# A change to a kernel

A Trainium2 kernel in raw Bass. Each change is traced through the code before it is run; then its result is given, and at the end why.

## The inputs

From the reference program:

~~~python
kernel_name = 'mk_adj_preln_d1_adj_r2_a1c786'
_drawn_inputs = setup_inputs
def setup_inputs(seed: int=0):
    np.random.seed(seed)
    _w = jnp.asarray
    def _rec_inputs():
        import jax
        import jax.numpy as jnp
        _gk = jax.random.key(seed)
        x = -0.0005207 + 1.001 * jax.random.normal(jax.random.fold_in(_gk, 1), (8, 1024, 64), jnp.float32)
        _a = jax.random.bernoulli(jax.random.fold_in(_gk, 2), 0.0078125, (8, 1024, 1024))
        adj = _a.astype(jnp.int32)
        return (x, adj)
    x, adj = _rec_inputs()
    def _L0_gnn_setup():
        import jax, jax.numpy as jnp
        import numpy as np
        B, M, D, H, NBT = (128, 128, 64, 8, 5)
        NEG_SLOPE = 0.2
        key = jax.random.key(seed)
        ks = jax.random.split(key, 10)
        s = 1.0 / np.sqrt(D)
        sp = 1.0 / np.sqrt(D * H)
        return {'atom_embeddings': jax.random.normal(ks[0], (B, M, D), dtype=jnp.float32), 'edges': jax.random.randint(ks[1], (B, M, M), 0, NBT, dtype=jnp.int32), 'Wq': jax.random.normal(ks[2], (D, D * H), dtype=jnp.float32) * s, 'bq': jnp.zeros((D * H,), dtype=jnp.float32), 'Wk': jax.random.normal(ks[3], (D, D * H), dtype=jnp.float32) * s, 'bk': jnp.zeros((D * H,), dtype=jnp.float32), 'Wv': jax.random.normal(ks[4], (D, D * H), dtype=jnp.float32) * s, 'bv': jnp.zeros((D * H,), dtype=jnp.float32), 'edge_bias': jax.random.normal(ks[5], (NBT, H), dtype=jnp.float32) * 0.1, 'Wp': jax.random.normal(ks[6], (D * H, D), dtype=jnp.float32) * sp, 'bp': jnp.zeros((D,), dtype=jnp.float32)}
    _L0_gnn_all = _L0_gnn_setup()
    _L0_gnn_in = {k: v for k, v in _L0_gnn_all.items() if k in ('Wq', 'bq', 'Wk', 'bk', 'Wv', 'bv', 'edge_bias', 'Wp', 'bp')}
    del _L0_gnn_all
    return {'x': x, 'adj': adj, 'L0_gnn_Wq': _L0_gnn_in['Wq'], 'L0_gnn_bq': _L0_gnn_in['bq'], 'L0_gnn_Wk': _L0_gnn_in['Wk'], 'L0_gnn_bk': _L0_gnn_in['bk'], 'L0_gnn_Wv': _L0_gnn_in['Wv'], 'L0_gnn_bv': _L0_gnn_in['bv'], 'L0_gnn_edge_bias': _L0_gnn_in['edge_bias'], 'L0_gnn_Wp': _L0_gnn_in['Wp'], 'L0_gnn_bp': _L0_gnn_in['bp']}
def setup_inputs(seed=0):
    import zlib
    import numpy as np
    out = dict(_drawn_inputs(seed))
    spreads = {'L0_gnn_bq': (0.0, 0.8),
     'L0_gnn_bk': (0.0, 0.8),
     'L0_gnn_bv': (0.0, 0.1),
     'L0_gnn_bp': (0.0, 0.1)}
    factors = {'L0_gnn_edge_bias': 6.929}
    for name, (base, spread) in spreads.items():
        noise = np.random.default_rng([zlib.crc32(name.encode()), seed]).standard_normal(out[name].shape)
        drawn = base * np.exp(spread * noise) if base else spread * noise
        out[name] = jnp.asarray(drawn.astype(out[name].dtype))
    for name, factor in factors.items():
        out[name] = (out[name] * factor).astype(out[name].dtype)
    return out
~~~

## The kernel

This version passes the check below. Parts that the changes do not touch are left out, as marked.

~~~python
from contextlib import ExitStack
import concourse.bass as bass
from concourse import mybir
ALU = mybir.AluOpType
ACT = mybir.ActivationFunctionType
AX_X = mybir.AxisListType.X
F32 = mybir.dt.float32
F32R = mybir.dt.float32r
BF16 = mybir.dt.bfloat16
I32 = mybir.dt.int32
P = 128
NEG = -(2.0 ** 100)
LEAST = -3.0e38
LEAST_KEPT = -(2.0 ** 90)
EPS = 1e-5
def preln_graph_attention(nc, x, adj, Wq, bq, Wk, bk, Wv, bv, edge_bias, Wp, bp, out):
    B, M, D = x.shape
    H = edge_bias.shape[1]
    assert (D, H, M, B % 2) == (64, 8, 1024, 0)
    TILES = B * M // P
    TPG = M // P
    MT = TPG // 2
    BLK = MT * P
    PAIRS = H // 2
    QSCALE = 1.0 / 8.0
    GQ = 16
    GPT = P // GQ
    CAP = 32
    SLOTS = TPG * CAP
    PPG = 4 * TPG
    RING = 8
    PARTS = ((0, 8), (8, 32), (32, 64))
    LOAD, CONV, TURN_A, COUNT, USED, RANK, VAL, ONEHOT = 0, 4, 5, 6, 7, 8, 9, 9
    MASK, MASK_OUT, TFILL, QFILL, BETA, COLSUM, VEC = 10, 14, 13, 9, 6, 18, 22
    SCORE, A_LINE, Y, TURN, PV, X_ADD, PROJ, NORM, SUM, OUT = 17, 19, 20, 21, 22, 24, 27, 28, 30, 31
    K0 = 32
    x_tiles = x.rearrange("b (t p) d -> p (b t) d", p=P)
    x_blocks = x.rearrange("b (k t p) d -> (b k) p t d", p=P, t=MT)
    out_blocks = out.rearrange("b (k t p) d -> (b k) p t d", p=P, t=MT)
    adj_tiles = adj.rearrange("b (t p) n -> (b t) p n", p=P)
    with ExitStack() as ctx, ExitStack() as prep, ExitStack() as fast:
        def sb(name, shape, dt=F32, stack=ctx):
            return stack.enter_context(nc.sbuf_tensor(name, shape, dt))
        def sem(name):
            return ctx.enter_context(nc.semaphore(name))
        ident = sb("ident", [P, P])
        q_bias = sb("q_bias", [P, H])
        u_rep = sb("u_rep", [P, 2, H, GQ], F32R)
        head_const = sb("head_const", [P, H])
        out_const = sb("out_const", [P, D])
        kind_bias = sb("kind_bias", [P, 5, H])
        flag_col = sb("flag_col", [P, 1])
        flag_top = sb("flag_top", [1, 1])
        other_kinds = sb("other_kinds", [1, 1], I32)
        x_all = sb("x_all", [P, TILES, D], F32, prep)
        x_sq = sb("x_sq", [P, TILES, D], F32, prep)
        nl_rest = sb("nl_rest", [P, TILES - TPG, P], F32R, prep)
        stage = sb("stage", [P, 2 * B - 2, 4 * P], F32R, prep)
        temp = sb("temp", [P, 3712], F32, prep)
        prep.close()
        q_hi = sb("q_hi", [P, 2, 2 * GPT, P], F32R, fast)
        q_lo = sb("q_lo", [P, 2, 2 * GPT, P], F32R, fast)
        t_sb = sb("t_sb", [P, 2, GPT, TPG, CAP], F32R, fast)
        w = sb("w", [P, 2 * RING, SLOTS], F32, fast)
        ot_sb = sb("ot_sb", [P, 2, H, P], F32, fast)
# ... lines 66 to 75 stand in the diff
        adj_in = sb("adj_in", [P, 2, M], I32, fast)
        adj_bf = sb("adj_bf", [P, 2, M], BF16, fast)
# ... lines 78 to 84 stand in the diff
        g_lo = sb("g_lo", [P, H, 2, D], F32R, fast)
        w_ext = sb("w_ext", [P, H, D + 1], F32, fast)
        both_halves = sb("both_halves", [P, D], F32R, fast)
        ones_r = sb("ones_r", [P, 2], F32R, fast)
        ident_bf = sb("ident_bf", [P, P], BF16, fast)
        groups = sb("groups", [P, GPT], BF16, fast)
        lower = sb("lower", [P, P], BF16, fast)
        counts_to = sb("counts_to", [P, CAP], F32, fast)
        counts_int = sb("counts_int", [P, CAP], I32, fast)
        same_q = sb("same_q", [P, GQ], F32, fast)
        same_h = sb("same_h", [P, H], F32, fast)
        head_rows = sb("head_rows", [P, 1], F32, fast)
        zeros = sb("zeros", [P, TPG * GPT], F32, fast)
        mask_bias = sb("mask_bias", [P, 1], F32, fast)
        cnt = sb("cnt", [P, 2, TPG * GPT], F32, fast)
        used = sb("used", [P, 2, TPG * GPT], BF16, fast)
        val = sb("val", [P, 2, TPG * GPT], F32, fast)
        square_sums_adj = sb("square_sums_adj", [P, TILES], F32, fast)
        cnt_sums = sb("cnt_sums", [P, TPG], F32, fast)
        val_max = sb("val_max", [P, TPG], F32, fast)
        val_top = sb("val_top", [P, TPG], F32, fast)
        wmax = sb("wmax", [P, 2 * RING], F32, fast)
        shift_neg = sb("shift_neg", [P, 2 * RING], F32, fast)
        shift = sb("shift", [P, 2 * RING], F32, fast)
        a_bias = sb("a_bias", [P, 2 * RING], F32, fast)
        den = sb("den", [P, H], F32, fast)
        den_inv = sb("den_inv", [P, H], F32, fast)
        alone = sb("alone", [P, 1], F32, fast)
        flag_parts = sb("flag_parts", [P, 4], F32, fast)
        fast.close()
        h_twice_hi = sb("h_twice_hi", [P, 2 * M], F32R)
        h_twice_lo = sb("h_twice_lo", [P, 2 * M], F32R)
        h_all = sb("h_all", [P, M], F32R)
        vproj = sb("vproj", [P, TPG, PAIRS, 2 * D])
        d_beta = sb("d_beta", [P, 2 * H * MT * B])
        g_parts = sb("g_parts", [P, H * D], F32R)
        vp_hi = sb("vp_hi", [P, H * D], F32R)
        vp_lo = sb("vp_lo", [P, H * D], F32R)
        d_w = sb("d_w", [P, 8, M])
        d_line = sb("d_line", [P, 2, M])
        masks = sb("masks", [P, TPG, M], BF16)
        d_adj = sb("d_adj", [P, 2, M], I32)
        qt = sb("qt", [P, 2, 2, BLK], F32R)
        o_copy = sb("o_copy", [P, BLK])
        o_norm = sb("o_norm", [P, MT, 2 * D])
        kind_share = sb("kind_share", [P, M])
        exp_unused = sb("exp_unused", [P, M], BF16)
        d_x = sb("d_x", [P, 2, MT, D])
        d_wmax, d_shift_neg, d_shift, d_a_bias = (sb(f"d_small{i}", [P, 8]) for i in range(4))
        d_den = sb("d_den", [P, 2, MT, 2])
        d_den_inv = sb("d_den_inv", [P, MT * 2])
# ... lines 136 to 138 left out
        mask_store = nc.dram_tensor("mask_store", (2, GPT * (P + GQ) * SLOTS), BF16, kind="Internal").ap()
# ... lines 140 to 167 left out
        consts_ready = sem("consts_ready")
# ... lines 169 to 171 left out
        square_sums = sem("square_sums")
        var_ready = sem("var_ready")
        rstd_ready = sem("rstd_ready")
        squares_ready = sem("squares_ready")
# ... lines 176 to 198 left out
        val_ready = sem("val_ready")
# ... lines 200 to 224 left out
        y_ready = sem("y_ready")
# ... lines 226 to 243 left out
        vals_noted = sem("vals_noted")
# ... lines 245 to 247 left out
        def pair(b, s, lag):
            p = s - lag
            return p if p >= 0 and not (isinstance(b, int) and b == B - 1 and p >= PPG) else None
        def every(b, s, lag, period):
            p = pair(b, s, lag)
            return p // period if p is not None and p % period == 0 else None
        def tile(b, s, lag):
            return every(b, s, lag, 4)
        def piece(b, s, lag, count, stride=1):
            for f in range(count):
                t = tile(b, s, lag + stride * f)
                if t is not None:
                    return t, f
            return None
        def q_piece(b, s, lag):
            for i in range(4):
                y = every(b, s, lag + 2 * i, 8)
                if y is not None:
                    return y, i
            return None
        def beta_piece(b, s, lag):
            for half in range(2):
                g = every(b, s, lag + 4 * half, PPG)
                if g is not None:
                    return g, half
            return None
        def later(count, least=1):
            return not isinstance(count, int) or count >= least
# ... lines 276 to 278 left out
        def dense_programs():
            UNITS = 2 * H * MT
            A, Y, TURN, SUM, EXP = 3, 4, 5, 5, 6
            PV, DEN_INV, O_COPY, ROWS, NORM, ADD = 15, 18, 22, 24, 25, 26
# ... lines 283 to 285 left out
            BETA = 54
# ... lines 287 to 305 left out
            y_ready = sem("d_y_ready")
# ... lines 307 to 341 left out
            def beta_graph(b, k):
                if isinstance(b, int) and b == 0 and k == 0:
                    return b
                return b + 1 if k == BETA and runs(b, UNITS) else None
# ... lines 346 to 391 left out
            def dense_gpsimd(pool):
# ... lines 393 to 401 left out
                def step(b, k):
                    if runs(b, k - A):
                        u = UNITS * b + k - A
                        i = (k - A) % 8
                        if later(u, 2):
                            pool.wait_ge(y_ready, u - 1)
                        pool.wait_ge(a_bias_ready, UNITS // 2 * b + (k - A) // 2 + 1)
                        pool.nop(nofuse=True)
                        nc.gpsimd.tensor_scalar(d_line[:, i % 2, :], d_w[:, i, :], 5.0, d_a_bias[:, i:i + 1],
                                                ALU.mult, ALU.add).then_inc(a_ready, 1)
# ... lines 412 to 415 left out
                    if block_at is not None and runs(b, k - CONST):
                        half = block_at % 2
                        pool.wait_ge(x_res_in[half], 16 * (b + block_at // 2) + 16)
                        nc.gpsimd.tensor_tensor(d_x[:, half], d_x[:, half],
                                                out_const[:, :].unsqueeze(1).to_broadcast([P, MT, D]), ALU.add)\
                            .then_inc(res_added, 1)
                    p = every(k, ADD, 8)
                    if p is not None and runs(b, k - ADD):
                        half = p // PAIRS % 2
                        pool.wait_ge(o_normed, 2 * PAIRS * b + p + 1)
                        for a in range(2):
                            pool.wait_ge(res_added, added_before(b, p) + a)
                            nc.gpsimd.tensor_tensor(d_x[:, half], d_x[:, half], o_norm[:, :, D * a:D * a + D], ALU.add)\
# ... lines 429 to 440 left out
            def dense_tensor(pe):
# ... lines 442 to 494 left out
                def turn_y(b, k):
                    u = UNITS * b + k
                    pe.wait_ge(y_ready, u + 1)
# ... lines 498 to 554 left out
            def dense_scalar(act):
# ... lines 556 to 588 left out
                def sum_exp(b, k):
# ... lines 590 to 595 left out
                    act.wait_ge(y_ready, u + 1)
# ... lines 597 to 618 left out
            def dense_vector(dve):
# ... lines 620 to 625 left out
                def add_beta(g):
# ... lines 627 to 629 left out
                    for half in range(2):
# ... lines 631 to 633 left out
                        nc.vector.tensor_tensor(dst, parts[:, 0, :, t], consts, ALU.add).then_inc(beta_parts, 1)
                        dve.wait_ge(beta_parts, 2 * g + half + 1)
                        nc.vector.tensor_tensor(dst, parts[:, 1, :, t], dst, ALU.add).then_inc(beta_ready, 1)
                def q_lo_part(b, k, a):
# ... lines 638 to 640 left out
                    nc.vector.scalar_tensor_tensor(qt[D:P, k // 8 % 2, a, :], misc[rows, :], q_bias[rows, 2 * c + a:2 * c + a + 1],
                                                   qt[0:D, k // 8 % 2, a, :].bitcast(F32), ALU.add, ALU.subtract)\
                        .then_inc(q_lo, 1)
                def kind_biases(b, k, t):
                    head, share, unit_bias = k // MT % H, kind_share[:, :], d_w[:, k % 8, :]
                    n = 7 * (UNITS * b + k)
                    nc.vector.tensor_scalar(unit_bias, masks[:, t, :], 0.0, NEG, ALU.is_equal, ALU.mult)\
                        .then_inc(kind_steps, 1)
                    for i, kind in enumerate((2, 3, 4)):
                        if later(n + 2 * i, 1):
                            dve.wait_ge(kind_steps, n + 2 * i + 1 if i else n)
                        nc.vector.tensor_scalar(share, masks[:, t, :], float(kind), kind_bias[:, kind, head:head + 1],
                                                ALU.is_equal, ALU.mult).then_inc(kind_steps, 1)
                        dve.wait_ge(kind_steps, n + 2 * i + 2)
                        nc.vector.tensor_tensor(unit_bias, unit_bias, share, ALU.add).then_inc(kind_steps, 1)
                    dve.wait_ge(kind_steps, n + 7)
                def take_scores(b, k):
                    u = UNITS * b + k
                    t = MT * (k // (UNITS // 2)) % TPG + k % MT
                    if k % (UNITS // 2) < MT:
                        dve.wait_ge(masks_ready, TPG * (b + k // UNITS) + t + 1)
                    if later(u, 8):
                        dve.wait_ge(y_turned, 2 * (u - 8) + 2)
                        dve.wait_ge(den_sums, u - 7)
                    dve.wait_ge(scores_ready, u + 1)
                    kind_biases(b, k, t)
                    dve.nop(nofuse=True)
                    nc.vector.tensor_tensor_reduce(d_w[:, k % 8, :], score_banks[k % 2][:, :],
                                                   d_w[:, k % 8, :], 0.25, LEAST,
                                                   ALU.add, ALU.max, d_wmax[:, k % 8:k % 8 + 1]).then_inc(scores_taken, 1)
                def step(b, k):
# ... lines 672 to 675 left out
                    if two:
# ... lines 677 to 679 left out
                        nc.vector.scalar_tensor_tensor(d_shift_neg[:, cols], d_wmax[:, cols], -5.0, beta_two,
                                                       ALU.mult, ALU.subtract).then_inc(neg_ready, 1)
                    if runs(b, k):
                        take_scores(b, k)
                    if two:
                        dve.wait_ge(neg_ready, n + 1)
                        nc.vector.scalar_tensor_tensor(d_shift[:, cols], d_wmax[:, cols], -1.0, d_shift_neg[:, cols],
                                                       ALU.mult, ALU.min).then_inc(shift_ready, 1)
                    if runs(b, k - Y):
                        i = (k - Y) % 8
                        dve.wait_ge(a_ready, UNITS * b + k - Y + 1)
                        nc.vector.scalar_tensor_tensor(d_w[:, i, :], d_w[:, i, :], d_shift[:, i:i + 1], d_line[:, i % 2, :],
                                                       ALU.add, ALU.max).then_inc(y_ready, 1)
# ... lines 693 to 698 left out
                    if two:
                        dve.wait_ge(shift_ready, n + 1)
                        nc.vector.tensor_tensor(d_a_bias[:, cols], d_shift[:, cols], beta_two, ALU.add)\
# ... lines 702 to 716 left out
                    p = every(k, NORM, 8)
                    if p is not None and runs(b, k - NORM):
# ... lines 719 to 722 left out
                        nc.vector.tensor_tensor(o_norm[:, :, :].rearrange("p t (a d) -> p (t a) d", a=2),
                                                misc[:, :].rearrange("p (i d) -> p i d", d=D),
                                                d_den_inv[:, :].unsqueeze(2).to_broadcast([P, 2 * MT, D]), ALU.mult)\
# ... lines 726 to 740 left out
        def _(sp):
# ... lines 742 to 755 left out
            def move_masks(b, t):
                par, before = t % 2, MT * b + t // 2
                whole = mask_store[par, 0:GPT * P * SLOTS].rearrange("(g q s) -> q g s", q=P, s=SLOTS)
                own = mask_store[par].rearrange("(g r s) -> r g s", r=P + GQ, s=SLOTS)[0:GQ]
# ... lines 760 to 774 left out
            def step(b, s):
# ... lines 776 to 786 left out
                last = piece(b, s, TFILL + 1, 4)
# ... lines 788 to 816 left out
            for s in range(K0):
                step(0, s)
            with sp.Fori(0, B - 1) as b:
                for s in range(K0, K0 + PPG):
                    step(b, s)
            for s in range(K0, K0 + PPG):
                step(B - 1, s)
            sp.wait_ge(kinds_known, 1)
            with sp.If(sp.value_load(other_kinds[0:1, 0:1]) > 0):
                dense_sync(sp)
        @block.gpsimd
        def _(pool):
            nc.gpsimd.memset(ident[:, :], 0.0).then_inc(ident_zero, 1)
            pool.wait_ge(ident_zero, 1)
            nc.gpsimd.affine_select(out=ident[:, :], in_=ident[:, :], compare_op=ALU.not_equal, fill=1.0, base=0,
                                    pattern=[[-1, P]], channel_multiplier=1).then_inc(ident_ready, 1)
            nc.gpsimd.memset(ones, 1.0).then_inc(ones_ready, 1)
            nc.gpsimd.memset(lower[:, :], 1.0).then_inc(ones_ready, 1)
            nc.gpsimd.iota(counts_int[:, :], pattern=[[1, CAP]], base=1, channel_multiplier=0).then_inc(ones_ready, 1)
            pool.wait_ge(ones_ready, 3)
            nc.gpsimd.tensor_scalar(counts_to[:, :], counts_int[:, :], 1.0, 0.0, ALU.mult, ALU.add).then_inc(consts_ready, 1)
            nc.gpsimd.affine_select(out=lower[:, :], in_=lower[:, :], compare_op=ALU.is_ge, fill=0.0, base=0,
                                    pattern=[[1, P]], channel_multiplier=-1).then_inc(consts_ready, 1)
            nc.gpsimd.memset(zeros[:, :], 0.0).then_inc(consts_ready, 1)
            nc.gpsimd.memset(val_top[:, :], 0.0).then_inc(consts_ready, 1)
            nc.gpsimd.memset(mask_bias[:, :], NEG).then_inc(consts_ready, 1)
            nc.gpsimd.memset(w_ext[:, :, :], 0.0).then_inc(consts_ready, 1)
            nc.gpsimd.memset(nat_sb[:, :, :, :, D:D + 1], 1.0).then_inc(consts_ready, 1)
            pool.wait_ge(consts_ready, 7)
            nc.gpsimd.memset(w_ext[D:D + 1, :, D:D + 1], 1.0).then_inc(consts_ready, 1)
            pool.wait_ge(consts_ready, 8)
            def convert(b, t):
                n = TPG * b + t
                pool.wait_ge(adj_landed[t % 2], 16 * (MT * b + t // 2 + 1))
                if later(n, 2):
                    pool.wait_ge(cnt_done, n - 1)
                pool.nop(nofuse=True)
                nc.gpsimd.tensor_scalar(adj_bf[:, t % 2, :], adj_in[:, t % 2, :], 1.0, 0.0, ALU.mult, ALU.add)\
                    .then_inc(adj_ready, 1)
            def add_heads(b, t):
                n, row = TPG * b + t, x_res[:, t // MT % 2, t % MT, :]
                pool.wait_ge(proj_taken, 2 * n + 2)
                pool.wait_ge(vec_added, n + 1)
                for i, heads in enumerate((4, 2, 1)):
                    if i:
                        pool.wait_ge(sum_steps, 3 * n + i)
                    nc.gpsimd.tensor_tensor(o_all[:, 0:heads, :], o_all[:, 0:heads, :], o_all[:, heads:2 * heads, :], ALU.add)\
                        .then_inc(sum_steps, 1)
                pool.wait_ge(sum_steps, 3 * n + 3)
                nc.gpsimd.tensor_tensor(row, row, o_all[:, 0, :], ALU.add).then_inc(summed, 1)
# ... lines 867 to 877 stand in the diff
                if p is not None:
                    for u in range(2):
                        line(b, p, u)
                t = tile(b, s, CONV)
                if t is not None:
                    convert(b, t)
                t = tile(b, s, SUM)
                if t is not None:
                    add_heads(b, t)
                t = tile(b, s, X_ADD)
                if t is not None and t % MT == 0:
                    half, g = t // MT % 2, b + t // TPG
                    pool.wait_ge(x_res_in[half], 16 * g + 16)
                    nc.gpsimd.tensor_tensor(x_res[:, half], x_res[:, half],
                                            out_const[:, :].unsqueeze(1).to_broadcast([P, MT, D]), ALU.add)\
                        .then_inc(x_added, 1)
            for s in range(K0):
                step(0, s)
            with pool.Fori(0, B - 1) as b:
                for s in range(K0, K0 + PPG):
                    step(b, s)
            for s in range(K0, K0 + PPG):
                step(B - 1, s)
            pool.wait_ge(kinds_known, 1)
            with pool.If(pool.value_load(other_kinds[0:1, 0:1]) > 0):
                dense_gpsimd(pool)
        @block.tensor
        def _(pe):
            pe.wait_ge(weights_in, 16 * 10)
            pe.wait_ge(ident_ready, 1)
            for src, dst, c0 in ((wq_in, turn_banks[0], 0), (wk_in, turn_banks[0], 256), (wv_in, turn_banks[1], 0)):
                for c in range(PAIRS):
                    last = pe.transpose(dst[:, c0 + D * c:c0 + D * c + D], src[:, P * c:P * c + P], ident[0:D, 0:D])
            last.then_inc(w_turned, 1)
            pe.wait_ge(wT_ready, 3)
            pe.wait_ge(ones_ready, 1)
            pe.wait_ge(bias_products, PAIRS)
            both = slice(0, D), slice(D, P)
            for a, rows in enumerate(both):
                first, second = score_banks[a][:, 0:512], score_banks[a][:, 512:1024]
                for c in range(PAIRS):
                    pe.matmul(first[0:D, D * c:D * c + D], wqT[rows, c, :], wkT[rows, c, :], start=True, stop=True)
                    pe.matmul(first[0:D, 256 + c:257 + c], wqT[rows, c, :], bk_col[rows, c:c + 1], start=True, stop=True)
                    pe.matmul(second[0:D, D * c:D * c + D], wvT[rows, c, :], wp_in[rows, c, :], start=True, stop=True)
                    for dst in both:
                        pe.matmul(second[dst, 256 + c:257 + c], wkT[rows, c, :], bq_col[rows, c:c + 1],
                                  start=True, stop=True)
                sums = (o_bank, misc)[a][:, 0:PAIRS]
                pe.matmul(sums, ones[rows, :], bqk[rows, :], start=True, stop=False)
                last = pe.matmul(sums, ones[0:1, :], eb_row[:, a, :], start=False, stop=True)
# ... lines 928 to 944 left out
            def adj_bank_uses(b, s):
# ... lines 946 to 948 left out
                t = tile(b, s, COUNT)
                if t is not None:
                    yield cnt_ready, TPG * b + t + 1
                due = piece(b, s, PROJ, 2)
                if due is not None:
                    yield proj_taken, 2 * (TPG * b + due[0]) + due[1] + 1
            def q_bank_uses(b, s):
                t = tile(b, s, RANK)
                if t is not None:
                    yield val_ready, TPG * b + t + 1
                due = beta_piece(b, s, BETA)
                if due is not None:
                    yield beta_picked, 2 * (b + due[0]) + due[1] + 1
                due = q_piece(b, s, QFILL)
# ... lines 963 to 977 left out
            def scores(b, p):
# ... lines 979 to 985 left out
                for u in range(2):
                    g = 2 * i + u
                    keys = t_sb[:, t % 2, g].rearrange("p t j -> p (t j)")
                    dst = row_bank[:, SLOTS * u:SLOTS * u + SLOTS]
# ... lines 990 to 992 left out
            def turn_y(b, p):
                n = PPG * b + p
                pe.wait_ge(y_ready, 2 * n + 2)
# ... lines 996 to 1071 left out
            def step(b, s):
                p = pair(b, s, SCORE)
                if p is not None:
                    scores(b, p)
                p = pair(b, s, TURN)
                if p is not None:
                    turn_y(b, p)
                p = pair(b, s, PV)
                if p is not None:
                    weigh(b, p)
                due = piece(b, s, TFILL, 4)
                if due is not None:
                    gather_keys(b, *due)
                due = piece(b, s, MASK, 4)
                if due is not None:
                    gather_masks(b, *due)
                p = pair(b, s, SCORE)
# ... lines 1089 to 1093 left out
                t = tile(b, s, COUNT)
                if t is not None:
                    count(b, t, s)
                due = piece(b, s, PROJ, 2)
# ... lines 1098 to 1104 left out
                due = beta_piece(b, s, BETA)
# ... lines 1106 to 1116 left out
                due = q_piece(b, s, QFILL)
# ... lines 1118 to 1158 left out
        def _(act):
# ... lines 1160 to 1276 left out
            def step(b, s):
                p = pair(b, s, TURN)
                if p is not None:
                    exp(b, p)
                p = pair(b, s, PV)
                if p is not None:
                    copy_o(b, p)
                due = piece(b, s, TFILL, 4)
                if due is not None:
                    copy_keys(b, *due)
                due = piece(b, s, MASK, 4)
                if due is not None:
                    copy_masks(b, *due)
                p = pair(b, s, SCORE)
# ... lines 1291 to 1295 left out
                due = q_piece(b, s, QFILL)
# ... lines 1297 to 1304 left out
                if g is not None:
                    act.wait_ge(vec_done, b + g + 1)
                    nc.scalar.activation(vecs[:, bass.ds(D * (b + g), D)], misc[:, 0:D], ACT.Copy).then_inc(vec_ready, 1)
# ... lines 1308 to 1318 left out
        def _(dve):
            def center(i):
                t, count = slice(*PARTS[i]), PARTS[i][1] - PARTS[i][0]
                dve.wait_ge(x_in[i], 16)
                nc.vector.tensor_reduce(row_sum[:, t], x_all[:, t, :], AX_X, ALU.add).then_inc(sums_ready, 1)
                dve.wait_ge(sums_ready, i + 1)
                nc.vector.scalar_tensor_tensor(x_all[:, t, :], row_sum[:, t].unsqueeze(2).to_broadcast([P, count, D]),
                                               -1.0 / D, x_all[:, t, :], ALU.mult, ALU.add).then_inc(centered, 1)
            def variance(i):
                t = slice(*PARTS[i])
                dve.wait_ge(squares_ready, i + 1)
                nc.vector.tensor_reduce(square_sum[:, t], x_sq[:, t, :], AX_X, ALU.add).then_inc(square_sums, 1)
                dve.wait_ge(square_sums, i + 1)
                nc.vector.tensor_scalar(row_var[:, t], square_sum[:, t], 1.0 / D, EPS, ALU.mult, ALU.add)\
                    .then_inc(var_ready, 1)
            def normed(i):
# ... lines 1335 to 1338 left out
                nc.vector.scalar_tensor_tensor(x_all[:, t, :], x_all[:, t, :], 0.0,
                                               row_rstd[:, t].unsqueeze(2).to_broadcast([P, count, D]),
                                               ALU.max, ALU.mult).then_inc(h_ready, 1)
# ... lines 1342 to 1351 left out
            nc.vector.scalar_tensor_tensor(bqk, bq_col, QSCALE, bk_col, ALU.mult, ALU.mult)
            for c in range(PAIRS):
                nc.vector.tensor_scalar(wp_bv[:, c, :], wp_in[:, c, :], bv_col[:, c:c + 1], None, ALU.mult)\
# ... lines 1355 to 1358 left out
            nc.vector.tensor_reduce(same_q[:, :], ident[:, :].rearrange("p (h q) -> p q h", q=GQ), AX_X, ALU.add)
            nc.vector.tensor_reduce(same_h[:, :], ident[:, :].rearrange("p (h q) -> p h q", q=GQ), AX_X, ALU.add)\
                .then_inc(flag_steps, 1)
            nc.vector.tensor_copy(ident_bf[:, :], ident[:, :])
            nc.vector.tensor_tensor(both_halves[:, :], ident[:, 0:D], ident[:, D:P], ALU.add)
            nc.vector.tensor_scalar(ones_r[:, :], ident[:, 0:2], 0.0, 1.0, ALU.mult, ALU.add)
# ... lines 1365 to 1371 left out
            for a in range(2):
                first, second = score_banks[a][:, 0:512], score_banks[a][:, 512:1024]
                for rows in both:
                    for z in range(2):
                        g_hi_part, g_lo_part = (part[rows].rearrange("p (c a) z d -> p a z c d", a=2)[:, a, z]
                                                for part in (g_hi, g_lo))
                        nc.vector.scalar_tensor_tensor(g_lo_part, first[0:D, 0:256].rearrange("p (c d) -> p c d", d=D),
                                                       QSCALE, g_hi_part.bitcast(F32), ALU.mult, ALU.subtract)
                    u_hi, u_lo = (u_rep[rows, k].rearrange("p (c a) q -> p a c q", a=2)[:, a] for k in range(2))
                    nc.vector.scalar_tensor_tensor(u_lo, first[0:D, 256:260].unsqueeze(2).to_broadcast([D, PAIRS, GQ]),
                                                   QSCALE, u_hi.bitcast(F32), ALU.mult, ALU.subtract).then_inc(folded, 1)
                nc.vector.tensor_scalar(q_bias[:, :].rearrange("p (c a) -> p a c", a=2)[:, a],
                                        second[:, 256:260], QSCALE, None, ALU.mult)
# ... lines 1385 to 1387 left out
            for rows in both:
                nc.vector.tensor_reduce(w_sum[rows, :], w_ext[0:D, :, 0:D].rearrange("p h d -> p d h"), AX_X, ALU.add)\
                    .then_inc(flag_steps, 1)
            dve.wait_ge(flag_steps, 5)
            nc.vector.tensor_tensor(same_h[:, :], same_h[:, :], head_const[:, :], ALU.mult).then_inc(w_sum_ready, 1)
            dve.wait_ge(w_sum_ready, 1)
            nc.vector.tensor_reduce(head_rows[:, :], same_h[:, :], AX_X, ALU.add).then_inc(consts_done, 1)
# ... lines 1395 to 1404 left out
            def take_counts(b, t):
                n = TPG * b + t
                dve.wait_ge(cnt_done, n + 1)
                dve.nop(nofuse=True)
                nc.vector.tensor_tensor_reduce(cnt[:, t % 2, :], adj_bank[:, 0:TPG * GPT], zeros[:, :], 1.0, 0.0,
                                               ALU.add, ALU.add, cnt_sums[:, t % TPG:t % TPG + 1]).then_inc(cnt_ready, 1)
# ... lines 1411 to 1413 left out
                if later(n, 2):
                    dve.wait_ge(rank_done, n - 1)
                nc.vector.tensor_scalar(used[:, t % 2, :], cnt[:, t % 2, :], 1.0, None, ALU.min).then_inc(used_ready, 1)
            def take_ranks(b, t):
                n = TPG * b + t
                dve.wait_ge(rank_done, n + 1)
                if later(n, 2):
                    dve.wait_ge(onehot_ready, 4 * n - 4)
                dve.nop(nofuse=True)
                nc.vector.tensor_tensor_reduce(val[:, t % 2, :], q_bank[:, 0:TPG * GPT], used[:, t % 2, :], 1.0, 0.0,
                                               ALU.mult, ALU.max, val_max[:, t % TPG:t % TPG + 1]).then_inc(val_ready, 1)
            def low_q(b, y, c):
                for a in range(2):
                    head, n = 2 * c + a, 4 * b + y
                    dve.wait_ge(q_hi_ready, 8 * n + 2 * c + 2)
                    nc.vector.scalar_tensor_tensor(q_lo[:, y % 2, :, GQ * head:GQ * head + GQ],
                                                   misc[:, 256 * a:256 * a + 256].rearrange("p (g q) -> p g q", q=GQ),
                                                   q_bias[:, head:head + 1],
                                                   q_hi[:, y % 2, :, GQ * head:GQ * head + GQ].bitcast(F32),
                                                   ALU.add, ALU.subtract).then_inc(q_lo_ready, 1)
            def pick_beta(b, g, half):
                n = b + g
                dve.wait_ge(beta_done, 2 * n + half + 1)
                nc.vector.scalar_tensor_tensor(beta_pick[:, half], misc[:, :].rearrange("p (g q) -> p g q", q=GQ),
                                               head_rows[:, :], same_q[:, :].unsqueeze(1).to_broadcast([P, CAP, GQ]),
                                               ALU.add, ALU.mult).then_inc(beta_picked, 1)
                dve.wait_ge(beta_picked, 2 * n + half + 1)
                nc.vector.tensor_reduce(beta[:, bass.ds(2 * PPG * b + 2 * PPG * g + CAP * half, CAP)],
                                        beta_pick[:, half], AX_X, ALU.add).then_inc(beta_ready, 1)
            def take_scores(b, p, u):
                n, t, i = PPG * b + p, p // 4, slot(p, u)
                if u == 0:
                    if p % 4 == 0:
                        dve.wait_ge(mask_in[t % 2], 16 * H * (MT * b + t // 2 + 1))
                    if later(n, RING):
                        dve.wait_ge(y_turned, n - RING + 1)
                    dve.wait_ge(scores_ready, n + 1)
                dve.nop(nofuse=True)
                nc.vector.tensor_tensor_reduce(w[:, i, :], row_bank[:, SLOTS * u:SLOTS * u + SLOTS],
                                               mask_rows[:, t % 2, p % 4 * 2 + u, :], 0.25, LEAST_KEPT,
                                               ALU.add, ALU.max, wmax[:, i:i + 1]).then_inc(scores_taken, 1)
            def mark(b, t, f):
                n, cols = TPG * b + t, 2 * GPT
                if f == 0:
                    dve.wait_ge(val_ready, n + 1)
                if later(n, 2):
                    dve.wait_ge(mask_filled, 4 * n - 8 + f + 1)
                    dve.wait_ge(t_filled, 4 * n - 8 + f + 1)
                nc.vector.tensor_tensor(onehot[:, t % 2, 2 * f:2 * f + 2].rearrange("p t g j -> p (t g) j"),
                                        val[:, t % 2, cols * f:cols * f + cols].unsqueeze(2).to_broadcast([P, cols, CAP]),
# ... lines 1464 to 1485 stand in the diff
                    if t % TPG == TPG - 1:
# ... lines 1487 to 1502 stand in the diff
                    cols = slice(slot(p - 1, 0), slot(p - 1, 0) + 4)
                    beta_four = beta[:, bass.ds(2 * PPG * b + 2 * p - 2, 4)]
                    if p % PPG == 1:
                        dve.wait_ge(beta_ready, 2 * (b + p // PPG) + 2)
                    dve.wait_ge(scores_taken, 2 * (PPG * b + p) + 2)
                    nc.vector.scalar_tensor_tensor(shift_neg[:, cols], wmax[:, cols], -5.0, beta_four,
                                                   ALU.mult, ALU.subtract).then_inc(neg_ready, 1)
                due = piece(b, s, ONEHOT, 4)
                if due is not None:
                    mark(b, *due)
                if four:
# ... lines 1514 to 1522 stand in the diff
                if isinstance(b, int) and b == B - 1:
                    flags(s)
            def norm(b, t, e):
                n, heads = TPG * b + t, slice(4 * e, 4 * e + 4)
                dve.wait_ge(proj_done, 2 * n + e + 1)
                if e == 0 and later(n):
                    dve.wait_ge(summed, n)
                parts = adj_bank[:, 0:4 * (D + 1)].rearrange("p (h d) -> p h d", d=D + 1)
                nc.vector.tensor_scalar(den[:, heads], parts[:, :, D], 1e-30, None, ALU.max).then_inc(den_ready, 1)
                if e == 0:
                    nc.vector.tensor_scalar(alone[:, :], parts[:, 0, D:D + 1], 0.5, None, ALU.is_lt).then_inc(alone_ready, 1)
                dve.wait_ge(den_ready, 2 * n + e + 1)
                nc.vector.reciprocal(den_inv[:, heads], den[:, heads]).then_inc(den_inv_ready, 1)
                if e == 0:
                    dve.wait_ge(alone_ready, n + 1)
                    if t % TPG == 0:
                        dve.wait_ge(vec_ready, b + t // TPG + 1)
                    if t % MT == 0:
                        dve.wait_ge(x_added, 2 * b + t // MT + 1)
                    nc.vector.scalar_tensor_tensor(x_res[:, t // MT % 2, t % MT, :], vecs[:, bass.ds(D * b + D * (t // TPG), D)], alone[:, :],
                                                   x_res[:, t // MT % 2, t % MT, :], ALU.mult, ALU.add)\
                        .then_inc(vec_added, 1)
                dve.wait_ge(den_inv_ready, 2 * n + e + 1)
                nc.vector.tensor_tensor(o_all[:, heads, :], parts[:, :, 0:D],
                                        den_inv[:, heads].unsqueeze(2).to_broadcast([P, 4, D]), ALU.mult)\
                    .then_inc(proj_taken, 1)
            def flags(s):
                if s == K0 + 12:
                    dve.wait_ge(vals_noted, B)
                    nc.vector.tensor_scalar(val_top[:, :], val_top[:, :], -float(CAP), None, ALU.add).then_inc(flag_steps, 1)
                if s == K0 + 13:
                    dve.wait_ge(kinds_noted, B)
                    dve.wait_ge(flag_steps, 6)
                    nc.vector.tensor_reduce(flag_parts[:, 0:1], square_sums_adj[:, :], AX_X, ALU.max).then_inc(flag_steps, 1)
                    nc.vector.tensor_reduce(flag_parts[:, 1:2], val_top[:, :], AX_X, ALU.max).then_inc(flag_steps, 1)
                if s == K0 + 14:
                    dve.wait_ge(flag_steps, 8)
                    nc.vector.tensor_reduce(flag_col[:, :], flag_parts[:, 0:2], AX_X, ALU.max).then_inc(flag_steps, 1)
                if s == K0 + 17:
                    dve.wait_ge(flag_turned, 1)
                    nc.vector.tensor_reduce(flag_top[:, :], misc[0:1, 0:P], AX_X, ALU.max).then_inc(flag_steps, 1)
                    dve.wait_ge(flag_steps, 10)
                    nc.vector.tensor_scalar(other_kinds[:, :], flag_top[:, :], 0.0, None, ALU.is_gt).then_inc(kinds_known, 1)
            for s in range(K0):
                step(0, s)
            with dve.Fori(0, B - 1) as b:
                for s in range(K0, K0 + PPG):
                    step(b, s)
            for s in range(K0, K0 + PPG):
                step(B - 1, s)
# ... lines 1573 to 1593 left out
~~~

## The check

Each version is built for the chip and then run in the instruction-level simulator with its race detector on. The run must end, and the outputs must be finite and agree with the reference within bounds. A version can fail by a data race, a semaphore race, a deadlock, NaN or inf, wrong values, a read of memory that it has not written, or a refusal by the build. The simulator fills memory that was never written with NaN and refuses most reads of bytes that still belong to an earlier tile.

## Change 1, to the kernel above

~~~diff
--- before.py
+++ after.py
@@ -66,10 +66,11 @@
         mask_own = sb("mask_own", [P, 2, GPT, TPG, CAP], BF16, fast)
         mask_rows = sb("mask_rows", [P, 2, GPT, SLOTS], BF16, fast)
         pt = sb("pt", [P, 2, 2, 2, P], F32, fast)
-        a_line = sb("a_line", [P, 4, SLOTS], F32, fast)
+        a_line = sb("a_line", [P, 2, SLOTS], F32, fast)
         o_all = sb("o_all", [P, H, D], F32, fast)
         beta_pick = sb("beta_pick", [P, 2, CAP, GQ], F32, fast)
         beta = sb("beta", [P, B * 2 * PPG], F32, fast)
+        vecs = sb("vecs", [P, B * D], F32, fast)
         nat_sb = sb("nat_sb", [P, 2, GPT, 2, D + 1], F32, fast)
         h_nl = sb("h_nl", [P, TPG, P], F32R, fast)
         h_stack = sb("h_stack", [P, 2 * M], F32R, fast)
@@ -78,7 +79,6 @@
         adj_t = sb("adj_t", [P, 2, TPG, P], F32R, fast)
         onehot = sb("onehot", [P, 2, TPG, GPT, CAP], F32R, fast)
         x_res = sb("x_res", [P, 2, MT, D], F32, fast)
-        vecs = sb("vecs", [P, B * D], F32, fast)
         mean_rep = sb("mean_rep", [P, P], F32, fast)
         w_sum = sb("w_sum", [P, D], F32, fast)
         g_hi = sb("g_hi", [P, H, 2, D], F32R, fast)
@@ -867,11 +867,11 @@
             def line(b, p, u):
                 n = 2 * PPG * b + 2 * p + u
                 i = slot(p, u)
-                if later(n, 4):
-                    pool.wait_ge(y_ready, n - 3)
+                if later(n, 2):
+                    pool.wait_ge(y_ready, n - 1)
                 pool.wait_ge(a_bias_ready, PPG // 2 * b + p // 2 + 1)
                 pool.nop(nofuse=True)
-                nc.gpsimd.tensor_scalar(a_line[:, i % 4, :], w[:, i, :], 5.0, a_bias[:, i:i + 1], ALU.mult, ALU.add)\
+                nc.gpsimd.tensor_scalar(a_line[:, i % 2, :], w[:, i, :], 5.0, a_bias[:, i:i + 1], ALU.mult, ALU.add)\
                     .then_inc(a_ready, 1)
             def step(b, s):
                 p = pair(b, s, A_LINE)
@@ -1464,22 +1464,20 @@
                                         counts_to[:, :].unsqueeze(1).to_broadcast([P, cols, CAP]), ALU.is_equal)\
                     .then_inc(onehot_ready, 1)
             def step(b, s):
-                t = tile(b, s, COUNT + 1)
-                if t is not None:
-                    take_counts(b, t)
-                t = tile(b, s, VAL)
-                if t is not None:
-                    take_ranks(b, t)
-                    if t % TPG == TPG - 1:
-                        dve.wait_ge(val_ready, TPG * b + t + 1)
-                        nc.vector.tensor_tensor(val_top[:, :], val_top[:, :], val_max[:, :], ALU.max).then_inc(vals_noted, 1)
                 p = pair(b, s, Y)
                 if p is not None:
                     for u in range(2):
                         i = slot(p, u)
                         dve.wait_ge(a_ready, 2 * PPG * b + 2 * p + u + 1)
-                        nc.vector.scalar_tensor_tensor(w[:, i, :], w[:, i, :], shift[:, i:i + 1], a_line[:, i % 4, :],
+                        nc.vector.scalar_tensor_tensor(w[:, i, :], w[:, i, :], shift[:, i:i + 1], a_line[:, i % 2, :],
                                                        ALU.add, ALU.max).then_inc(y_ready, 1)
+                t = tile(b, s, COUNT + 1)
+                if t is not None:
+                    take_counts(b, t)
+                p = pair(b, s, SCORE)
+                if p is not None:
+                    for u in range(2):
+                        take_scores(b, p, u)
                 t = tile(b, s, USED)
                 if t is not None:
                     flag_used(b, t)
@@ -1487,16 +1485,12 @@
                         dve.wait_ge(adj_copied, TPG * b + t + 1)
                         cols = square_sums_adj[:, bass.ds(TPG * b + t - TPG + 1, TPG)]
                         nc.vector.tensor_tensor(cols, cols, cnt_sums[:, :], ALU.subtract).then_inc(kinds_noted, 1)
-                due = beta_piece(b, s, BETA + 1)
+                due = piece(b, s, NORM, 2)
                 if due is not None:
-                    pick_beta(b, *due)
-                due = q_piece(b, s, QFILL + 1)
-                if due is not None:
-                    low_q(b, *due)
-                p = pair(b, s, SCORE)
-                if p is not None:
-                    for u in range(2):
-                        take_scores(b, p, u)
+                    norm(b, *due)
+                t = tile(b, s, VAL)
+                if t is not None:
+                    take_ranks(b, t)
                 four = p is not None and p % 2 == 1
                 if four:
                     n = PPG // 2 * b + p // 2
@@ -1514,9 +1508,15 @@
                     dve.wait_ge(neg_ready, n + 1)
                     nc.vector.scalar_tensor_tensor(shift[:, cols], wmax[:, cols], -1.0, shift_neg[:, cols],
                                                    ALU.mult, ALU.min).then_inc(shift_ready, 1)
-                due = piece(b, s, NORM, 2)
+                if t is not None and t % TPG == TPG - 1:
+                    dve.wait_ge(val_ready, TPG * b + t + 1)
+                    nc.vector.tensor_tensor(val_top[:, :], val_top[:, :], val_max[:, :], ALU.max).then_inc(vals_noted, 1)
+                due = beta_piece(b, s, BETA + 1)
                 if due is not None:
-                    norm(b, *due)
+                    pick_beta(b, *due)
+                due = q_piece(b, s, QFILL + 1)
+                if due is not None:
+                    low_q(b, *due)
                 if four:
                     dve.wait_ge(shift_ready, n + 1)
                     nc.vector.tensor_tensor(a_bias[:, cols], shift[:, cols], beta_four, ALU.add).then_inc(a_bias_ready, 1)
~~~

### Trace

1. The diff, hunk by hunk.
- Allocation: `a_line` goes from `[P, 4, SLOTS]` to `[P, 2, SLOTS]`, and `vecs` moves from after `x_res` to after `beta`.
- Pool `line`: wait `y_ready, n - 3` from `n >= 4` becomes `n - 1` from `n >= 2`; index `i % 4` becomes `i % 2`.
- DVE `step`: Y goes first and reads `a_line[:, i % 2]`; then take_counts and take_scores.
- Next: USED, `norm`, `take_ranks`, then neg and `mark`.
- Last: shift, the `val_top` update, `pick_beta`, `low_q`, `a_bias`.
- PSUM touched by moved reads: `adj_bank`, `q_bank`, `misc`, `row_bank`.

2. Addresses, counted from the start of `prep`, in bytes per partition. `x_all` 0–16384, `x_sq` to 32768, `nl_rest` (56·128·4) to 61440, `stage` (14·512·4) to 90112, `temp` (3712·4) to 104960. For `fast`: `q_hi` to 16384, `q_lo` 32768, `t_sb` 49152, `w` 65536, `ot_sb` 73728, `mask_own` 81920, `mask_rows` 90112, `pt` 94208. New `a_line` ends at 96256, `o_all` 98304, `beta_pick` 102400, `beta` 104448, `vecs` 106496. `nat_sb` starts at 106496, exactly where it started before, since 2048 bytes left `a_line` and 2048 came with `vecs`. Everything from `mean_rep` on moves down by 2048, but lies above 166016, far past the end of `temp`. Constants written during setup therefore do not fall on `prep` data. Total use does not grow.

3. Which new overlaps with `temp` appear? `vecs` now covers bytes 104448–104960 of `temp`; `o_all` now covers 96256–98304, which `a_line` covered before; `beta_pick` now covers 98304–100352, which `o_all` covered before; `beta` lies wholly inside `temp`.
The `vecs` write is ACT's `nc.scalar.activation(vecs..., misc[:, 0:D], ...)` after `act.wait_ge(vec_done, b + g + 1)`. With VEC = 22 this follows PE's `turn_y` of step 21, which waited on `y_ready`, hence on DVE's step 20 and on Pool's lines. All DVE, Pool and PE setup reads are behind it.
The view layout of `temp` (lines 140 to 167) is left out.

4. `beta_pick` and `beta` are first written at DVE step 7. Could a setup reader of the newly covered bytes still be running? DVE's own setup reads come earlier, and the `beta_done` wait likely covers them too. The write waits on `beta_done`, which PE signals after its setup matmuls, and matmuls complete in program order. ACT setup reads reach this point through products that PE consumed; those lines are left out. Older bytes of `temp` were already overwritten by the same instruction at this same step, so the timing of the overlay is not new, only its extent. No printed line shows an unordered reader.

5. `a_line` with two slots. `slot` is not printed, but `slice(slot(p - 1, 0), slot(p - 1, 0) + 4)` on 16 columns fits 2p+u mod 16, so `i % 2` is u. For p=0, lines n=0 and 1 write slots 0 and 1 with no wait. For p=1, u=0, n=2 the wait is `y_ready >= 1`, which means Y of n=0, the previous reader of slot 0, is done. For n=3 it is `>= 2`, Y of n=1. For b=3, p=0, n=192 waits for 191, Y of n=190, slot 0. The last, n=511, waits for 510, Y of n=509. Y itself waits `a_ready, 2 * PPG * b + 2 * p + u + 1`, exactly its line. The reuse distance of two matches the wait.

6. Does the tighter wait deadlock Pool with DVE? Pool step s issues line(p=s-19) and needs Y(p-1), issued at DVE step p+19 = s. That Y is now first in DVE step s and needs line(p-1) from Pool step s-1. For `a_bias`, an even p=2k needs DVE step 2k+18, while Pool's step is 2k+19. Both edges point backwards. With Y first, DVE supplies this before any wait on PE in that step, so the chain is loosened.

7. Python variables after reordering. `p` is the SCORE value when `four = p is not None and p % 2 == 1` is taken; `norm` and `take_ranks` have their own locals. `t` is last set by `tile(b, s, VAL)` and is what `if t is not None and t % TPG == TPG - 1` reads later; `mark(b, *due)` changes only `due`. `n` is set under `four` and still holds at the `a_bias` wait. The names are right.

8. DVE against PE in one step. `take_scores` waits `scores_ready, n + 1`, and `scores` is the first block of PE step s. That block needs q pieces whose `low_q` calls are at steps up to 16 for a tile starting at 17, so DVE step s-1 at the latest. Its `y_turned` wait is for p-8, PE step s-4. `norm` needs `proj_done` from PE step s-1, `summed` from Pool lag 30 of the previous tile (step s-2 for e=0), `vec_ready` (lag 22) and `x_added` (lag 24). `take_counts` needs COUNT from s-1, and `take_ranks` needs RANK from s-1. So DVE needs from PE step s nothing beyond `scores`.
In return PE's PROJ in step s can wait on this step's `cnt_ready` or `proj_taken`, which now arrive earlier.
Within PE step s, this step's later `low_q` and `pick_beta` can hold only the `misc` users, which stand at the end of PE's step, after everything that DVE step s waits for. The bodies in lines 963 to 977 and 1098 to 1158 are left out.

9. Same-engine dependencies at the new neighbours. The Trainium skill warns that a DVE read right after a DVE write needs a semaphore.
- Y reads `shift`: `a_bias` waited `shift_ready`, the line waited `a_bias_ready`, and Y waits `a_ready`. Ordered.
- neg reads `wmax`: `scores_taken, 2 * (PPG * b + p) + 2`. Ordered.
- `mark` reads `val`: `val_ready, n + 1` at f=0, and VAL still precedes it in the step (both lag 9).
- `val_top` keeps its own `val_ready` wait. `val_max` is rewritten only four steps later.
- neg reads `beta`: written at steps 7 and 11, needed at 18, with its `beta_ready` wait.
- `norm` keeps all waits of its chain.

10. PSUM banks. `take_ranks` reads `q_bank` later, but PE's next write waits through `q_bank_uses` on `val_ready`; `norm` and `take_counts` release `adj_bank` through `proj_taken` and `cnt_ready`. Semaphores carry these orders, so moving a read inside the step cannot uncover a write. Each moved reader still waits for its PE or ACT producer.

11. Tail. For the last b=7, VAL of t=7 is at s=37=K0+5 and the `vals_noted, B` wait is at K0+12. `kinds_noted` is made at K0+4, waited for at K0+13. Pool's last lines have p=31 at s=50, and Y comes at 51, inside the range to 63. No count is lost.

12. Weighing. No printed line gives a fault. The riskiest new access is Pool's write of `a_line[:, i % 2, :]`, closed by `pool.wait_ge(y_ready, n - 1)`; next is the wider overlay of `beta_pick` and `vecs` on `temp`, ordered through `beta_done` and `vec_done` except for unseen setup readers. The remaining doubt is a race there or a cycle in unprinted PE waits. The forecast is a pass.

Verdict before the run: it passes the check (chance of passing: 85 in 100).

### Result

The version passed the check.

## Why change 1 passed

A near version failed with a data race:

~~~text
RaceCondition: Single-core race (core 0)
WRITE(temp) without proper synchronization with prior op WRITE(nat_sb) which is Pool instruction #17, but this WRITE is only synchronized with Pool instructions through #4.
Prior Instruction I-819 :  PL Memset out=[dt.float32@nat_sb_set+64:[[2080, 128], [65, 32]]] mode=Const constant=1065353216  update:S[consts_ready]++1
Current Instruction I-12601 : DVE TensorReduce wait:S[squares_ready]>=1 out=[dt.float32@temp_set+3648:[[3712, 128], [1, 8]]] in=[dt.float32@x_sq_set:[[4096, 128], [64, 8], [1, 64]]] op=AluOpType.add axis=AxisListType.X  update:S[square_sums]++1
~~~

From that version to this one:

~~~diff
--- before.py
+++ after.py
@@ -71,4 +71,5 @@
         beta_pick = sb("beta_pick", [P, 2, CAP, GQ], F32, fast)
         beta = sb("beta", [P, B * 2 * PPG], F32, fast)
+        vecs = sb("vecs", [P, B * D], F32, fast)
         nat_sb = sb("nat_sb", [P, 2, GPT, 2, D + 1], F32, fast)
         h_nl = sb("h_nl", [P, TPG, P], F32R, fast)
@@ -79,5 +80,4 @@
         onehot = sb("onehot", [P, 2, TPG, GPT, CAP], F32R, fast)
         x_res = sb("x_res", [P, 2, MT, D], F32, fast)
-        vecs = sb("vecs", [P, B * D], F32, fast)
         mean_rep = sb("mean_rep", [P, P], F32, fast)
         w_sum = sb("w_sum", [P, D], F32, fast)
~~~

`sb` stacks buffers in declaration order, and `prep` and `fast` share an address range. `temp` occupies bytes 90112–104960 per partition. Halving `a_line` removes 2048 bytes below `nat_sb`; placing `vecs` (512 fp32, 2048 bytes) before `nat_sb` restores its start to 106496, past `temp`. The line that keeps this right is `vecs = sb("vecs", [P, B * D], F32, fast)` in its new place.

In the near version `vecs` stays after `x_res`, so `nat_sb` starts at 104448. Pool's setup memset of `nat_sb[:, :, :, :, D:D + 1]` puts its first 1.0 at element 64, byte 104704. The message's `temp_set+3648` is 90112 + 14592 = 104704, the same byte, where `variance(0)` writes eight square sums. DVE was synchronized with Pool only through #4, and the memset is #17, so nothing ordered the two writes.

Rule, from the code and the message: two engines' writes to shared bytes need a semaphore between them. In this version `vecs` covers the tail of `temp` instead. Its printed writer is ACT's copy behind `act.wait_ge(vec_done, b + g + 1)`, in the loop after setup. The two `a_line` slots are safe through `pool.wait_ge(y_ready, n - 1)`: line n waits for the reader of line n-2.

On a chip. No chip run of this version is shown, and a pass in the simulator leaves that open.

The trace in hindsight. The forecast was right. Step 2 decided it: it added up both stacks and found `nat_sb` back at 106496, beyond the end of `temp` at 104960; step 5 matched the `a_line` reuse distance to its wait. Step 11 is false where it says "`kinds_noted` is made at K0+4": USED is 7, so t=7 gives s = 7 + 28 = 35, which is K0+3, still before the wait at K0+13. Step 8 is false where it says that `cnt_ready` now arrives earlier: `take_counts` was first in DVE's step and now stands behind Y and its `a_ready` wait; only `proj_taken` moved forward. No cycle follows, since that `a_ready` comes from Pool's step s-1. Steps 3, 4 and 8 leaned on left-out lines (the layout of `temp`, ACT's setup reads, PE's waits), and step 5 on the unprinted `slot`. The pass settles for the checker the open doubts of a setup race on the overlay and of a cycle in PE's waits.

To carry over. When a buffer in a stack that overlays a closed setup stack shrinks or moves, recompute the start of every later buffer and check which ones are written by setup constants without a wait on the readers and writers of the old stack. Here one 2048-byte buffer moved ahead of `nat_sb` decides between a race and a pass.
